# A change to a kernel

A Trainium2 kernel in raw Bass. Each change is traced through the code before it is run; then its result is given, and at the end why.

## The inputs

From the reference program:

~~~python
kernel_name = 'mk_prb_d1_jaxref_r4_5b2987'
~~~

The reference program's inputs, by name, type and shape:

~~~text
L0_attn_hidden_states: float32 [1, 2048, 1024]
L0_attn_in_proj_w: float32 [10304, 1024]
L0_attn_conv_weight: float32 [6144, 4]
L0_attn_conv_bias: float32 [6144]
L0_attn_dt_bias: float32 [64]
L0_attn_A_log: float32 [64]
L0_attn_D: float32 [64]
L0_attn_norm_weight: float32 [4096]
L0_attn_out_proj_w: float32 [1024, 4096]
L0_ffn_W_base: float32 [1024, 1024]
L0_ffn_b_base: float32 [1024]
L0_ffn_W_router: float32 [8, 1024]
L0_ffn_b_router: float32 [8]
L0_ffn_lora_A: float32 [8, 1024, 16]
L0_ffn_lora_B: float32 [8, 16, 1024]
~~~

## The kernel

This version passes the check below. Parts that the changes do not touch are left out, as marked.

~~~python
from contextlib import ExitStack
import concourse.bass as bass
from concourse import mybir
F32 = mybir.dt.float32
F16 = mybir.dt.float16
BF16 = mybir.dt.bfloat16
I32 = mybir.dt.int32
ALU = mybir.AluOpType
ACT = mybir.ActivationFunctionType
AX = mybir.AxisListType
P = 128
L = 2048
DM = 1024
KT = DM // P
H, HD, NS, G = 64, 64, 128, 8
HG = H // G
GC = HG * HD
XT = GC // P
TAPS = 4
NCT = XT + 2
NU = NCT + 4
ST = 512
NC = ST // P
CHUNKS = L // P
HALF = L // 2
STEPS = 2 * G
E, R = 8, 16
ER = E * R
AUX = H + E + ER
EPS = 1e-5
SCALE = 64.0
LN_POW = -0.5
OUT_POW2 = SCALE ** 4
A_DT, A_W, A_ELA, A_ETOT, A_NLA = range(5)
REC_D = 5 * NC * HG
REC_NW = REC_D + HG
REC_LA = REC_NW + XT
PARTS = 3
LAW = 32
REC = REC_LA + NC * LAW // 2
C_ID, C_LE, C_GT, C_NEG, C_HOT, C_K = 0, P, 2 * P, 3 * P, 4 * P, 4 * P + HG * P
CST = C_K + E
CW = NCT * (TAPS + 1)
def at_least(engine, sem, value):
    if isinstance(value, int) and value <= 0:
        return
    engine.wait_ge(sem, value)
def prologue(nc, ext, d, keep):
    xn, Wb, ident32, stage = keep["xn"], keep["W"], keep["ident32"], keep["stage"]
    ORDER = [2, 3, 0, 1]
    rows = [T * NC + c for T in ORDER for c in range(NC)]
    NF = KT + 3
    ring = lambda n: (n + SHIFT - NF) % RING
    order = [KT, KT + 1] + list(range(KT)) + [KT + 2]
    FIRST_SLOTS = NU + XT - NF
    TAKE, LOAD = 5, 3
    with ExitStack() as ctx:
        def sb(name, shape, dt=F32):
            return ctx.enter_context(nc.sbuf_tensor("p_" + name, shape, dt))
        def sem(name):
            return ctx.enter_context(nc.semaphore("p_" + name))
        xrow = sb("xrow", [P, 3, DM])
        xnrow = sb("xnrow", [P, 2, DM])
# ... lines 64 to 72 left out
        stats = sb("stats", [P, 2, 6])
        mv = sb("mv", [P, 2])
        veps = sb("veps", [P, 1])
        rstd = sb("rstd", [P, 1])
        mhalf = sb("mhalf", [P, 1])
# ... lines 78 to 90 left out
        part = sb("part", [P, PARTS, CHUNKS, H], BF16)
        rec = sb("rec", [P, 2 * STEPS, REC])
        zst = sb("zst", [P, GC])
        ps = [ctx.enter_context(nc.psum_tensor(f"p_ps{i}", [P, 512], F32)) for i in range(8)]
        PT, PA, PB, PH, PD = ps[0:2], ps[2], ps[3:5], ps[5], ps[6:8]
        s_cst = sem("cst")
        s_x = [sem("x0"), sem("x1"), sem("x2")]
        s_w = [sem(f"w{r}") for r in range(RING)]
        s_whi, s_wlo = sem("whi"), sem("wlo")
        s_init = sem("init")
        s_st, s_mv, s_ve, s_rs, s_xnr = sem("st"), sem("mv"), sem("ve"), sem("rs"), sem("xnr")
        s_tr, s_hi, s_lo = sem("tr"), sem("hi"), sem("lo")
        s_aux, s_auxs, s_sm, s_hw = sem("aux"), sem("auxs"), sem("sm"), sem("hw")
        s_ht, s_hh, s_hl = sem("ht"), sem("hh"), sem("hl")
        s_base, s_xb, s_or = sem("base"), sem("xb"), sem("or")
        s_o = [sem("o0"), sem("o1")]
        s_xd, s_z, s_rec = sem("xd"), sem("z"), sem("rec")
        s_dec, s_ddec, s_pdec = sem("dec"), sem("ddec"), sem("pdec")
        block = ctx.enter_context(nc.Block())
        NCST = 8
        @block.sync
        def _(sp):
            def x_row(i):
                sp.dma_start(xrow[:, i % 3, :], ext["x"][rows[i] * P:(rows[i] + 1) * P, :]).then_inc(s_x[i % 3], 16)
            x_row(0)
            sp.dma_start(cst[:], ext["cst"]).then_inc(s_cst, 16)
            for i, t in enumerate(("dt_bias", "b_router", "A_log", "D", "b_base")):
                dst = (bias_row[:, 0:H], bias_row[:, H:H + E], alog[:], dvec[:], bbase[:])[i]
                sp.dma_start(dst, ext[t].to_broadcast([P, dst.shape[1]])).then_inc(s_cst, 16)
            sp.dma_start(nwall[:], ext["norm_w"]).then_inc(s_cst, 16)
            sp.dma_start(keep["cw"][:], ext["conv"]).then_inc(s_cst, 16)
            x_row(1)
            srcs = [ext["w_base"][k] for k in range(KT)] + [ext["w_aux"][k] for k in range(2)] + [ext["lora_B"]]
            for n, q in enumerate(order):
                if n >= RING:
                    sp.wait_ge(s_wlo, n - RING + 1)
                sp.dma_start(stage[:, ring(n), 0:srcs[q].shape[1]], srcs[q]).then_inc(s_w[ring(n)], 16)
            x_row(2)
            sp.wait_ge(s_init, 1)
            for g in range(G):
                sp.dma_start(d["state"][g], zst[:]).then_inc(s_z, 16)
            for i in range(CHUNKS):
                sp.wait_ge(s_or, i + 1)
                r = rows[i]
                sp.dma_start(d["part_out"][r * P:(r + 1) * P, :], orow[:, i % 2, :]).then_inc(s_o[i % 2], 16)
                if i + 3 < CHUNKS:
                    x_row(i + 3)
                if i in (LOAD, TAKE + 1):
                    for q in range(RING) if i == LOAD else range(RING, 2 * RING):
                        if i == LOAD:
                            sp.wait_ge(s_wlo, NF)
                        else:
                            sp.wait_ge(keep["w_split"], q - RING + 1)
                        b = (q + SHIFT) % RING
                        sp.dma_start(stage[:, b, :], ext["w_proj"][0, q]).then_inc(keep["stage_full"][b], 16)
                if i % NC == NC - 1 and i // NC < 2:
                    t = i // NC
                    sp.wait_ge(s_lo, 2 * (i + 1))
                    sp.dma_start(d["xn"][t], xn[:, t].rearrange("p k h t -> p (k h t)")).then_inc(s_xd, 16)
            sp.wait_ge(s_rec, 1)
            sp.dma_start(d["rec"], rec[:]).then_inc(s_dec, 16)
            sp.wait_ge(s_dec, 16)
            sp.wait_ge(s_z, 16 * G)
            sp.wait_ge(s_xd, 32)
            for b in range(RING):
                sp.wait_ge(keep["stage_full"][b], 32)
            for b in range(2):
                sp.wait_ge(s_o[b], 16 * (CHUNKS // 2))
        def wview(q, h):
            return Wb[:, FIRST_SLOTS + q, h, 0:4 * AUX if KT <= q < KT + 2 else DM]
        @block.scalar
        def _(act):
            act.wait_ge(s_cst, 16 * NCST)
            nc.scalar.activation(expa[:], alog[:], ACT.Exp).then_inc(s_pdec, 1)
            def split(n):
                q = order[n]
                act.wait_ge(s_w[ring(n)], 16 * (n // RING + 1))
                w = wview(q, 0)
                nc.scalar.activation(w, stage[:, ring(n), 0:w.shape[1]], ACT.Copy, scale=SCALE).then_inc(s_whi, 1)
            for i in range(CHUNKS):
                T, c = i // NC, i % NC
                for b in range(2):
                    act.wait_ge(s_tr, 2 * i + b + 1)
                    if c == 0 and T >= 2:
                        act.wait_ge(s_base, 2 * NC * (T - 1))
                        act.wait_ge(s_xd, 16 * (T - 1))
                    nc.scalar.activation(xn[:, T % 2, 4 * b:4 * b + 4, 0, c * P:(c + 1) * P],
                                         PT[b][:].rearrange("p (k t) -> p k t", k=4), ACT.Copy).then_inc(s_hi, 1)
                if i == 0:
                    split(0)
                    split(1)
                act.wait_ge(s_aux, i + 1)
                if i:
                    act.wait_ge(s_hw, i)
                nc.scalar.activation(aux[:], PA[:, 0:AUX], ACT.Copy, scale=1.0 / SCALE).then_inc(s_auxs, 1)
                if i == 0:
                    for n in range(2, NF):
                        split(n)
                if i == TAKE:
                    for q in range(FIRST_SLOTS):
                        b = (q + SHIFT) % RING
                        act.wait_ge(keep["stage_full"][b], 16)
                        nc.scalar.activation(Wb[:, q, 0, :], stage[:, b, :], ACT.Copy, scale=SCALE).then_inc(keep["w_high"], 1)
                act.wait_ge(s_ht, i + 1)
                if i:
                    act.wait_ge(s_base, 2 * i)
                nc.scalar.activation(hwT[:, 0, :], PH[:, 0:P], ACT.Copy).then_inc(s_hh, 1)
            act.wait_ge(s_ddec, 1)
            nc.scalar.activation(tmp[:], tmp[:], ACT.Exp).then_inc(s_pdec, 1)
            act.wait_ge(s_pdec, 2)
            nc.scalar.activation(tmp[:], tmp[:], ACT.Ln, bias=onesf[:, 0:1]).then_inc(s_pdec, 1)
            for n, arr in enumerate((A_ELA, A_W, A_ETOT)):
                for b in range(2):
                    act.wait_ge(s_tr, 2 * CHUNKS + 2 * n + b + 1)
                    for s in range(2):
                        o = arr * NC * HG
                        dst = rec[:, :, o:o + NC * HG].rearrange("p (f g s) (c h) -> p f s g c h", f=2, s=2, h=HG)
                        last = nc.scalar.activation(
                            dst[:, b, s], PD[b][:].rearrange("p (s c g h) -> p s g c h", s=2, c=NC, h=HG)[:, s], ACT.Exp)
                    last.then_inc(s_hi, 1)
        @block.gpsimd
        def _(pool):
            nc.gpsimd.memset(mhalf[:], LN_POW).then_inc(s_init, 1)
            pool.wait_ge(s_init, 4)
            for i in range(CHUNKS):
                pool.wait_ge(s_ve, i + 1)
                nc.gpsimd.tensor_tensor(rstd[:], veps[:], mhalf[:], ALU.pow).then_inc(s_rs, 1)
        @block.vector
        def _(dve):
            chain = [0]
            s_c = keep["s_chain"]
            def link(ins):
                chain[0] += 1
                ins.then_inc(s_c, 1)
                dve.wait_ge(s_c, chain[0])
            nc.vector.memset(zst[:], 0.0).then_inc(s_init, 1)
            nc.vector.memset(keep["halo"][:], 0.0).then_inc(s_init, 1)
            link(nc.vector.memset(onesf[:], 1.0))
            dve.wait_ge(s_cst, 16 * NCST)
            nc.vector.tensor_copy(ident32[:], cst[:, C_ID:C_ID + P])
            nc.vector.tensor_copy(keep["ident16"][:], cst[:, C_ID:C_ID + P])
            nc.vector.tensor_copy(keep["identb"][:], cst[:, C_ID:C_ID + P])
            nc.vector.tensor_copy(keep["neg"][:], cst[:, C_NEG:C_NEG + P])
            nc.vector.memset(rec[:, :, REC_LA:REC], 0.0)
            link(nc.vector.tensor_copy(keep["hot"][:], cst[:, C_HOT:C_HOT + HG * P]))
            nc.vector.tensor_scalar(nwall[:], nwall[:], SCALE, None, ALU.mult).then_inc(s_init, 1)
            def split(n):
                q = order[n]
                dve.wait_ge(s_whi, n + 1)
                hi, lo = wview(q, 0), wview(q, 1)
                nc.vector.scalar_tensor_tensor(lo, stage[:, ring(n), 0:lo.shape[1]], SCALE, hi,
                                               op0=ALU.mult, op1=ALU.subtract).then_inc(s_wlo, 1)
            def norm(i):
                dve.wait_ge(s_x[i % 3], 16 * (i // 3 + 1))
                nc.vector.bn_stats(stats[:, 0, :], xrow[:, i % 3, 0:512])
                link(nc.vector.bn_stats(stats[:, 1, :], xrow[:, i % 3, 512:DM]))
                link(nc.vector.bn_aggr(mv[:], stats[:]))
                if i:
                    dve.wait_ge(s_rs, i)
                nc.vector.tensor_scalar(veps[:], mv[:, 1:2], EPS, None, ALU.add).then_inc(s_ve, 1)
                dve.wait_ge(s_rs, i + 1)
                if i >= 2:
                    dve.wait_ge(s_tr, 2 * (i - 1))
                nc.vector.tensor_scalar(xnrow[:, i % 2, :], xrow[:, i % 3, :], mv[:, 0:1], rstd[:, 0:1],
                                        ALU.subtract, ALU.mult).then_inc(s_xnr, 1)
            def low(i):
                T, c = i // NC, i % NC
                for b in range(2):
                    dve.wait_ge(s_hi, 2 * i + b + 1)
                    hl = xn[:, T % 2, 4 * b:4 * b + 4, :, c * P:(c + 1) * P]
                    nc.vector.tensor_tensor(hl[:, :, 1, :], PT[b][:].rearrange("p (k t) -> p k t", k=4),
                                            hl[:, :, 0, :], ALU.subtract).then_inc(s_lo, 1)
            norm(0)
            norm(1)
            low(0)
            split(0)
            split(1)
            for i in range(CHUNKS):
                dve.wait_ge(s_auxs, i + 1)
                nc.vector.tensor_tensor(dtraw[:, rows[i], :], aux[:, 0:H], bias_row[:, 0:H], ALU.add)
                link(nc.vector.tensor_tensor(gate[:], aux[:, H:H + E], bias_row[:, H:H + E], ALU.add))
                link(nc.vector.max(zs[:], gate[:]))
                src = zs[:]
# ... lines 274 to 289 left out
                nc.vector.tensor_tensor(hw[:].rearrange("p (e r) -> p e r", r=R),
                                        aux[:, H + E:AUX].rearrange("p (e r) -> p e r", r=R),
                                        gate[:].unsqueeze(2).to_broadcast([P, E, R]), ALU.mult).then_inc(s_hw, 1)
                if i >= 2:
                    dve.wait_ge(s_o[i % 2], 16 * (i // 2))
                nc.vector.tensor_tensor(orow[:, i % 2, :], xrow[:, i % 3, :], bbase[:], ALU.add).then_inc(s_xb, 1)
                if i == 0:
                    for n in range(2, NF):
                        split(n)
                dve.wait_ge(s_hh, i + 1)
                nc.vector.tensor_tensor(hwT[:, 1, :], PH[:, 0:P], hwT[:, 0, :], ALU.subtract).then_inc(s_hl, 1)
                if i + 1 < CHUNKS:
                    low(i + 1)
                if i + 2 < CHUNKS:
                    norm(i + 2)
                if i == TAKE:
                    for q in range(FIRST_SLOTS):
                        dve.wait_ge(keep["w_high"], q + 1)
                        nc.vector.scalar_tensor_tensor(Wb[:, q, 1, :], stage[:, (q + SHIFT) % RING, :], SCALE, Wb[:, q, 0, :],
                                                       op0=ALU.mult, op1=ALU.subtract).then_inc(keep["w_split"], 1)
                dve.wait_ge(s_xb, i + 1)
                for b in range(2):
# ... lines 312 to 314 left out
                last.then_inc(s_or, 1)
            nc.vector.scalar_tensor_tensor(tmp[:], dtraw[:], -1.0, dtraw[:], op0=ALU.mult, op1=ALU.min).then_inc(s_ddec, 1)
            dve.wait_ge(s_pdec, 3)
            link(nc.vector.scalar_tensor_tensor(dtraw[:], dtraw[:], 0.0, tmp[:], op0=ALU.max, op1=ALU.add))
            nc.vector.scalar_tensor_tensor(a_t[:], dtraw[:], -1.0, expa[:].unsqueeze(1).to_broadcast([P, CHUNKS, H]),
                                           op0=ALU.mult, op1=ALU.mult).then_inc(s_ddec, 1)
            def rec4(src, o, w, neg=None):
                dst = rec[:, :, o:o + NC * HG].rearrange("p (f g s) (c h) -> p f s g c h", f=2, s=2, h=HG)
                s4 = src.rearrange("p (f s c) (g h) -> p f s g c h", f=2, s=2, h=HG)
                for f in range(2):
                    for s in range(2):
                        nc.vector.tensor_scalar(dst[:, f, s], s4[:, f, s], w, None, ALU.mult)
# ... lines 327 to 333 left out
            for b in range(2):
                dve.wait_ge(s_hi, 2 * CHUNKS + b + 1)
                dve.wait_ge(s_tr, 2 * CHUNKS + b + 1)
                link(nc.vector.tensor_copy(la[:].rearrange("p c h -> p (c h)")[:, b * 512:(b + 1) * 512], PD[b][:]))
                nc.vector.tensor_scalar(la[:, 0, 0:1], la[:, 0, 0:1], 1.0, None, ALU.mult).then_inc(s_ddec, 1)
            dve.wait_ge(s_ddec, 4)
            rec4(la[:], A_NLA * NC * HG, -1.0)
# ... lines 341 to 349 left out
                s4 = part[:, n].rearrange("p (f s c) (g h) -> p f s g c h", f=2, s=2, h=HG)
                for f in range(2):
                    for s in range(2):
                        last = nc.vector.tensor_copy(recb[:, f, s, :, :, n, :], s4[:, f, s])
            link(last)
            dve.wait_ge(s_hi, 2 * CHUNKS + 6)
            nc.vector.tensor_copy(cnt[:, 0:1], cnt[:, 1:2]).then_inc(s_rec, 1)
        @block.tensor
        def _(pe):
            pe.wait_ge(s_init, 4)
            def transposes(i):
                for b in range(2):
                    pe.wait_ge(s_xnr, i + 1)
                    if i:
                        pe.wait_ge(s_lo, 2 * (i - 1) + b + 1)
                    for k in range(4):
                        last = nc.tensor.transpose(PT[b][:, k * P:(k + 1) * P], xnrow[:, i % 2, (4 * b + k) * P:(4 * b + k + 1) * P], ident32[:])
                    last.then_inc(s_tr, 1)
            def three(out, lhs, rhs, first, stop):
                for n, (a, b) in enumerate(((0, 0), (0, 1), (1, 0))):
                    last = nc.tensor.matmul(out, lhs(a), rhs(b), start=first and n == 0, stop=stop and n == 2)
                return last
            transposes(0)
            for i in range(CHUNKS):
                T, c = i // NC, i % NC
                pe.wait_ge(s_lo, 2 * (i + 1))
                def xl(k):
                    return lambda h: xn[:, T % 2, k, h, c * P:(c + 1) * P]
                if i == 0:
                    pe.wait_ge(s_wlo, 2)
                else:
                    pe.wait_ge(s_auxs, i)
                for k in range(KT):
                    last = three(PA[:, 0:AUX], xl(k),
                                 lambda h: Wb[:, FIRST_SLOTS + KT + k // 4, h, (k % 4) * AUX:(k % 4 + 1) * AUX], k == 0, k == KT - 1)
                last.then_inc(s_aux, 1)
                if i + 1 < CHUNKS:
                    transposes(i + 1)
                if i:
                    pe.wait_ge(s_or, i)
                for b in range(2):
                    for k in range(KT):
                        if i == 0 and b == 0:
                            pe.wait_ge(s_wlo, 3 + k)
                        three(PB[b][:], xl(k), lambda h: Wb[:, FIRST_SLOTS + k, h, b * 512:(b + 1) * 512], k == 0, False)
                    if b == 0:
                        pe.wait_ge(s_hw, i + 1)
                        if i:
                            pe.wait_ge(s_hl, i)
                        nc.tensor.transpose(PH[:, 0:P], hw[:], ident32[:]).then_inc(s_ht, 1)
                pe.wait_ge(s_hl, i + 1)
                if i == 0:
                    pe.wait_ge(s_wlo, NF)
                for b in range(2):
                    three(PB[b][:], lambda h: hwT[:, h, :], lambda h: Wb[:, FIRST_SLOTS + KT + 2, h, b * 512:(b + 1) * 512],
                          False, True).then_inc(s_base, 1)
            pe.wait_ge(s_ddec, 2)
            for n, mat in enumerate((cst[:, C_LE:C_LE + P], cst[:, C_GT:C_GT + P], onesf[:])):
                for b in range(2):
                    if n:
                        pe.wait_ge(s_hi, 2 * CHUNKS + 2 * (n - 1) + b + 1)
                    if n == 1:
                        pe.wait_ge(s_ddec, 3 + b)
                    nc.tensor.matmul(PD[b][:], mat, a_t[:].rearrange("p c h -> p (c h)")[:, b * 512:(b + 1) * 512],
                                     start=True, stop=True).then_inc(s_tr, 1)
OUT_SLOTS = [NU + n for n in range(XT)]
SPLITS = {(0, 0, 1): OUT_SLOTS[:2], (0, 1, 0): OUT_SLOTS[2:], (0, 2, 1): [0, 1], (0, 3, 0): [2, 3],
          (0, 3, 1): [4], (1, 0, 1): [5, 6], (1, 1, 0): [7], (1, 1, 1): [8, 9]}
SILU_MID, SILU_END = {1: [0, 1], 2: [3, 4], 3: [5, 6, 7]}, {1: [2]}
STREAM = [q for key in sorted(SPLITS) for q in SPLITS[key]]
NSTREAM = len(STREAM)
RING = 3
SHIFT = (NSTREAM - NU) % RING
FIRST_USES = [sum((q + SHIFT) % RING == r for q in range(NU)) for r in range(RING)]
STEP_USES = [len(range(r, NSTREAM, RING)) for r in range(RING)]
def loads_into(ring, j, b):
    return FIRST_USES[ring] + j * STEP_USES[ring] + b // RING + 1
def entries_back(b):
    return RING if b >= RING else b + NSTREAM - max(x for x in range(NSTREAM) if x % RING == b)
FILL = (1, 1, 1, 2)
HALVES = sum(FILL)
def units_done(c, place):
    first = c * HALVES + sum(FILL[:place])
    return [h // 2 for h in range(first, first + FILL[place]) if h % 2]
def main_loop(nc, ext, d, keep):
    xn, W, ident32, stage = keep["xn"], keep["W"], keep["ident32"], keep["stage"]
    ident16, identb, neg, hot, cw, halo = (keep[k] for k in ("ident16", "identb", "neg", "hot", "cw", "halo"))
    with ExitStack() as ctx:
        def sb(name, shape, dt=F32):
            return ctx.enter_context(nc.sbuf_tensor("m_" + name, shape, dt))
        def sem(name):
            return ctx.enter_context(nc.semaphore("m_" + name))
# ... lines 442 to 464 left out
        sumsq, var, rstd, mhalf = norms[:, 0:2], norms[:, 2:4], norms[:, 4:6], norms[:, 6:7]
        ps = [ctx.enter_context(nc.psum_tensor(f"m_ps{i}", [P, 512], F32)) for i in range(8)]
# ... lines 467 to 474 left out
        rec_full = [sem("rec_full0"), sem("rec_full1")]
# ... lines 476 to 494 left out
        def record(s, n, c):
            o = (n * NC + c) * HG
            return rec[:, s, o:o + HG]
        def heads(ap):
            return ap.rearrange("p (h q) -> p h q", q=HD)
        def per_head(row):
            return row.unsqueeze(2).to_broadcast([P, HG, HD])
        def splits_before(j, q):
            return NU + j * NSTREAM + STREAM.index(q) + 1
        def steps(engine, body):
            body(0, False)
            with engine.Fori(1, STEPS - 1) as j:
                body(j, False)
            body(STEPS - 1, True)
        @block.sync
        def _(sp):
            def weights(n, src, ring, back):
                at_least(sp, w_split, n - back + 1)
                sp.dma_start(stage[:, ring, :], src).then_inc(stage_full[ring], 16)
            def record_in(s, j):
                if not (isinstance(j, int) and j == 0):
                    at_least(sp, z_split, 8 * j - NC * (1 - s))
                sp.dma_start(rec[:, s, :], d["rec"][:, bass.ds(2 * j + s, 1), :]).then_inc(rec_full[s], 16)
            def state_load(j, g):
                at_least(sp, st_done, 8 * (j - 1) + 1)
                sp.dma_start(state_in[:], d["state"][bass.ds(g, 1), :, :].rearrange("a p c -> p (a c)")).then_inc(state_full, 16)
# ... lines 521 to 529 left out
            def stream(j, g, gnext, lo, hi):
                for b in range(lo, hi):
                    q = STREAM[b]
                    src = (ext["w_out"][bass.ds(g, 1), q - NU] if q >= NU else ext["w_proj"][bass.ds(gnext, 1), q])
                    weights(NU + j * NSTREAM + b, src.rearrange("a p n -> p (a n)"), b % RING,
                            entries_back(b))
# ... lines 536 to 589 left out
        def _(act):
# ... lines 591 to 605 left out
            def unit_out(v, q, k):
                act.wait_ge(proj_done, NU * v + q + 1)
                if q < NCT:
                    at_least(act, conv_done, NCT * v + q - 1)
                    nc.scalar.activation(raw[:, q % 2, TAPS - 1:], p_proj[q % 2][:], ACT.Copy,
                                         scale=1.0 / SCALE).then_inc(proj_evac, 1)
                else:
                    at_least(act, z_done, NC * (v - 1) + q - NCT + 1)
                    nc.scalar.activation(sg[:, q - NCT, :], p_proj[q % 2][:], ACT.Copy,
                                         scale=1.0 / SCALE).then_inc(proj_evac, 1)
            def gate_silu(v, q):
                act.wait_ge(proj_evac, NU * v + q + 1)
                nc.scalar.activation(sg[:, q - NCT, :], sg[:, q - NCT, :], ACT.Silu).then_inc(sg_ready, 1)
            def silu(v, vp, q):
                if q >= NCT:
                    gate_silu(v, q)
                    return
                act.wait_ge(conv_done, NCT * v + q + 1)
                if q < XT:
                    if q == 0:
                        at_least(act, xtr_done, NC * (v - 1))
                    nc.scalar.activation(xT[:, vp, q, :], conv[:, q % 2, :], ACT.Silu).then_inc(silu_done, 1)
                else:
                    nc.scalar.activation(conv[:, q % 2, :], conv[:, q % 2, :], ACT.Silu).then_inc(silu_done, 1)
                    act.wait_ge(silu_done, NCT * v + q + 1)
                    if q == XT:
                        at_least(act, inter_done, NC * (v - 1))
                        at_least(act, misc_done, NC * (v - 1))
                    nc.scalar.activation(bc[:, vp, q - XT, 0, :], conv[:, q % 2, :], ACT.Copy).then_inc(bc_high, 1)
            def state_high(k, src):
                at_least(act, inter_done, k)
                nc.scalar.activation(st16[:, 0, :], src, ACT.Copy).then_inc(st_high, 1)
            def decay_exps(k, s, c, b):
                act.wait_ge(dec_done, 2 * k + b + 1)
                if b == 0:
                    at_least(act, g_split, k)
                for h in range(4):
                    i = 4 * b + h
                    last = nc.scalar.activation(dec[:, i, :], p_dec[:, h * P:(h + 1) * P], ACT.Exp,
                                                bias=record(s, A_NLA, c)[:, i:i + 1])
                last.then_inc(exp_done, 1)
            def la_out(v, vp):
                act.wait_ge(la_tr, v + 1)
                at_least(act, dec_done, 2 * NC * (v - 1))
                nc.scalar.activation(laT[:, vp, :], p_la, ACT.Copy).then_inc(la_ready, 1)
            def weights_high(j, s, c, place, last):
                for q in SPLITS.get((s, c, place), []):
                    if q >= NU or not last:
                        b = STREAM.index(q)
                        split_high(j, NU + j * NSTREAM + b, q, b % RING, loads_into(b % RING, j, b))
# ... lines 656 to 668 left out
            for q in (NCT, NCT + 1):
                gate_silu(0, q)
            act.wait_ge(rec_full[0], 16)
            decay_exps(0, 0, 0, 0)
            def body(j, last):
                for s in range(2):
                    ahead = not (last and s == 1)
                    v = 2 * j + s
                    for c in range(NC):
                        k = 8 * j + NC * s + c
                        units = lambda place: units_done(c, place) if ahead else []
                        silus = lambda which: which.get(c, []) if ahead else []
                        if c == NC - 1 and ahead:
                            la_out(v + 1, 1 - s)
                        act.wait_ge(xtr_done, k + 1)
                        at_least(act, z_split, k)
                        nc.scalar.activation(xs[:], p_x[:], ACT.Copy).then_inc(xs_ready, 1)
                        act.wait_ge(misc_done, k + 1)
                        at_least(act, snew_done, k)
                        nc.scalar.activation(bs16[:], p_bs, ACT.Copy).then_inc(misc_evac, 1)
                        act.wait_ge(dtx_done, k + 1)
                        at_least(act, intra_done, k)
                        nc.scalar.activation(dx16[:, 0, :], dtx[:], ACT.Copy).then_inc(dx_high, 1)
# ... lines 692 to 707 left out
                        if not (last and s == 1 and c == NC - 1):
                            act.wait_ge(st_done, k + 1)
                            if s == 1 and c == NC - 1:
                                act.wait_ge(state_full, 16 * (j + 2))
                                state_high(k + 1, state_in[:])
                            else:
                                state_high(k + 1, state[:])
                        for q in units(2):
                            unit_out(v + 1, q, k)
                        act.wait_ge(y_done, k + 1)
                        at_least(act, ztr_done, k)
                        nc.scalar.activation(z16[:, 1, :], y[:], ACT.Square, accum_out=sumsq[:, c % 2:c % 2 + 1]).then_inc(sq_done, 1)
                        act.wait_ge(z_done, k + 1)
                        nc.scalar.activation(z16[:, 0, :], xs[:], ACT.Copy).then_inc(z_high, 1)
                        weights_high(j, s, c, 1, last)
                        for q in silus(SILU_END):
                            silu(v + 1, (s + 1) % 2, q)
                        if c == NC - 1 and ahead:
                            act.wait_ge(rec_full[1 - s], 16 * (j + 1) if s == 0 else 16 * (j + 2))
                        if c < NC - 1 or ahead:
                            decay_exps(k + 1, s if c < NC - 1 else 1 - s, (c + 1) % NC, 0)
                        for q in units(3):
                            unit_out(v + 1, q, k)
            steps(act, body)
        @block.gpsimd
        def _(pool):
            nc.gpsimd.memset(mhalf, LN_POW).then_inc(mhalf_ready, 1)
            pool.wait_ge(mhalf_ready, 1)
            def body(j, last):
                for s in range(2):
                    for c in range(NC):
                        k = 8 * j + NC * s + c
                        if c == 0:
                            pool.wait_ge(rec_full[s], 16 * (j + 1))
                        pool.wait_ge(dx_split, k + 1)
                        nc.gpsimd.tensor_tensor(heads(dtx[:]), heads(dtx[:]), per_head(record(s, A_W, c)),
                                                ALU.mult).then_inc(wx_done, 1)
                        nc.gpsimd.tensor_tensor(heads(xs[:]), heads(xs[:]), per_head(rec[:, s, REC_D:REC_D + HG]),
                                                ALU.mult).then_inc(skip_done, 1)
                        pool.wait_ge(var_done, k + 1)
                        at_least(pool, acc_done, 2 * (k - 1))
                        nc.gpsimd.tensor_tensor(rstd[:, c % 2:c % 2 + 1], var[:, c % 2:c % 2 + 1], mhalf,
                                                ALU.pow).then_inc(rstd_done, 1)
            steps(pool, body)
        @block.vector
        def _(dve):
            def split_low(q, ring, n):
                dve.wait_ge(w_high, n + 1)
                sc = SCALE if q < NU else rec[:, 0, REC_NW + q - NU:REC_NW + q - NU + 1]
                nc.vector.scalar_tensor_tensor(W[:, q, 1, :], stage[:, ring, :], sc, W[:, q, 0, :],
                                               op0=ALU.mult, op1=ALU.subtract).then_inc(w_split, 1)
            def weights_low(j, s, c, place, last):
                for q in SPLITS.get((s, c, place), []):
                    if q >= NU or not last:
                        b = STREAM.index(q)
                        split_low(q, b % RING, NU + j * NSTREAM + b)
            def group_constants(j):
                at_least(dve, conv_done, 2 * NCT * j)
                g = j % G
                nc.vector.tensor_copy(cwg[:], cw[:, bass.ds(g * CW, CW)]).then_inc(cw_ready, 1)
                dve.wait_ge(cw_ready, j + 1)
            def convolve(j, s, q):
# ... lines 770 to 780 left out
                nc.vector.tensor_copy(r[:, 0:n], carried).then_inc(halo_in, 1)
                nc.vector.tensor_scalar(a, r[:, n:n + ST], w(n), w(TAPS), ALU.mult, ALU.add).then_inc(conv_step, 1)
                dve.wait_ge(halo_in, NCT * v + q + 1)
                for t in range(n - 1, -1, -1):
# ... lines 785 to 789 left out
            def bc_low(v, vp, q):
                dve.wait_ge(bc_high, 2 * v + q - XT + 1)
                nc.vector.tensor_tensor(bc[:, vp, q - XT, 1, :], conv[:, q % 2, :], bc[:, vp, q - XT, 0, :],
                                        ALU.subtract).then_inc(bc_split, 1)
            def state_low(k, src):
                dve.wait_ge(st_high, k + 1)
                nc.vector.tensor_tensor(st16[:, 1, :], src, st16[:, 0, :], ALU.subtract).then_inc(st_split, 1)
            def zt_out(k):
                dve.wait_ge(ztr_done, k + 1)
                at_least(dve, out_done, 2 * k)
                nc.vector.tensor_copy(zT16[:], p_zT).then_inc(zt_evac, 1)
            def add_out(k, b, s, c):
                dve.wait_ge(out_done, 2 * k + b + 1)
                if b == 0:
                    dve.wait_ge(rstd_done, k + 1)
                o = acc[:, s, c, b * 512:(b + 1) * 512]
                nc.vector.scalar_tensor_tensor(o, p_out[:], rstd[:, c % 2:c % 2 + 1], o, op0=ALU.mult,
                                               op1=ALU.add).then_inc(acc_done, 1)
            group_constants(0)
            for q in range(NU):
# ... lines 810 to 817 left out
            def body(j, last):
                for s in range(2):
# ... lines 820 to 822 left out
                    for c in range(NC):
# ... lines 824 to 826 left out
                        if c == 0:
                            dve.wait_ge(rec_full[s], 16 * (j + 1))
                            if s == 1 and ahead:
                                group_constants(j + 1)
                        dve.wait_ge(xs_ready, k + 1)
                        at_least(dve, wx_split, k)
                        nc.vector.tensor_tensor(heads(dtx[:]), heads(xs[:]), per_head(record(s, A_DT, c)),
                                                ALU.mult).then_inc(dtx_done, 1)
                        dve.wait_ge(dx_high, k + 1)
                        nc.vector.tensor_tensor(dx16[:, 1, :], dtx[:], dx16[:, 0, :], ALU.subtract).then_inc(dx_split, 1)
                        dve.wait_ge(inter_done, k + 1)
                        at_least(dve, sq_done, k)
# ... lines 839 to 860 left out
                        nc.vector.tensor_tensor(heads(state[:]), heads(src[:]), per_head(record(s, A_ETOT, c)),
                                                ALU.mult).then_inc(st_scaled, 1)
                        for q in units_done(c - 1, 3) if ahead and c else []:
                            if q < NCT:
                                convolve(nj, ns, q)
                        dve.wait_ge(snew_done, k + 1)
                        dve.wait_ge(st_scaled, k + 1)
                        nc.vector.tensor_tensor(state[:], state[:], p_v[:], ALU.add).then_inc(st_done, 1)
                        if not first:
                            add_out(k - 1, 1, ps_, pc)
# ... lines 871 to 874 left out
                        dve.wait_ge(ydx_done, k + 1)
                        nc.vector.tensor_tensor(y[:], y[:], p_y[:], ALU.add).then_inc(y_done, 1)
                        if c == 0:
                            dve.wait_ge(sg_ready, NC * v + 2)
# ... lines 879 to 881 left out
                        nc.vector.scalar_tensor_tensor(xs[:], y[:], SCALE, sg[:, c, :], op0=ALU.mult,
                                                       op1=ALU.mult).then_inc(z_done, 1)
                        dve.wait_ge(sq_done, k + 1)
                        at_least(dve, rstd_done, k - 1)
                        nc.vector.tensor_scalar(var[:, c % 2:c % 2 + 1], sumsq[:, c % 2:c % 2 + 1], OUT_POW2 / GC,
                                                EPS * OUT_POW2, ALU.mult, ALU.add).then_inc(var_done, 1)
                        dve.wait_ge(z_high, k + 1)
                        nc.vector.tensor_tensor(z16[:, 1, :], xs[:], z16[:, 0, :], ALU.subtract).then_inc(z_split, 1)
                        for q in units_done(c, 0) + units_done(c, 1) + units_done(c, 2) if ahead else []:
                            if q < NCT:
# ... lines 892 to 900 left out
        def _(pe):
            def three(out, lhs, rhs, first, stop):
                for n, (a, b) in enumerate(((0, 0), (0, 1), (1, 0))):
                    last = nc.tensor.matmul(out, lhs(a), rhs(b), start=first and n == 0, stop=stop and n == 2)
                return last
            def half_unit(v, vp, h, ready):
                q, part = h // 2, h % 2
                out = p_proj[q % 2][:]
                if part == 0:
                    at_least(pe, proj_evac, NU * v + q - 1)
                    at_least(pe, w_split, ready(min(q, NCT) if q < NCT else NU - 1))
                for k in range(4 * part, 4 * part + 4):
                    if q < NCT:
                        last = three(out, lambda x: W[:, q, x, k * P:(k + 1) * P], lambda x: xn[:, vp, k, x, :],
                                     k == 0, k == KT - 1)
                    else:
                        t = (q - NCT) * P
                        last = three(out, lambda x: xn[:, vp, k, x, t:t + P],
                                     lambda x: W[:, NCT + k // 2, x, (k % 2) * 512:(k % 2 + 1) * 512],
                                     k == 0, k == KT - 1)
                if part:
                    last.then_inc(proj_done, 1)
            def out_half(k, b, fresh=None):
                at_least(pe, acc_done, 2 * k + b)
                for i in range(XT):
                    if fresh is not None:
                        pe.wait_ge(w_split, splits_before(fresh, NU + i))
                    last = three(p_out[:], lambda x: zT16[:, x, i, :],
                                 lambda x: W[:, NU + i, x, b * 512:(b + 1) * 512], i == 0, i == XT - 1)
                last.then_inc(out_done, 1)
            def gated_transposes(k):
                pe.wait_ge(z_split, k + 1)
                for x in range(2):
                    for i in range(XT):
                        last = nc.tensor.transpose(p_zT[:, x, i, :], z16[:, x, i * P:(i + 1) * P], ident16[:])
                last.then_inc(ztr_done, 1)
            def la_transpose(v, s, arrived):
                pe.wait_ge(rec_full[s], arrived)
                at_least(pe, g_done, NC * v - 1)
                nc.tensor.transpose(p_la, rec[:, s, REC_LA:REC].bitcast(BF16), identb[:]).then_inc(la_tr, 1)
            def decays(k, v, s, c, b):
                if b == 0 and c == 0:
                    pe.wait_ge(la_ready, v + 1)
                at_least(pe, exp_done, 2 * k + b)
                nc.tensor.matmul(p_dec[:], identb[:], neg[:].unsqueeze(1).to_broadcast([P, 4, P]), start=True, stop=False)
                rows = slice(c * LAW, (c + 1) * LAW)
                for h in range(4):
                    i = 4 * b + h
                    last = nc.tensor.matmul(p_dec[:, h * P:(h + 1) * P], hot[rows, i * P:(i + 1) * P], laT[rows, s, :],
                                            start=False, stop=h == 3)
                last.then_inc(dec_done, 1)
# ... lines 952 to 955 left out
            def body(j, last_step):
                for s in range(2):
# ... lines 958 to 961 left out
                    for c in range(NC):
                        k = 8 * j + NC * s + c
                        first = isinstance(k, int) and k == 0
                        t = slice(c * P, (c + 1) * P)
                        def fill(place, lo=0, hi=9):
                            if ahead:
                                h0 = c * HALVES + sum(FILL[:place])
                                for h in range(h0 + lo, h0 + min(FILL[place], hi)):
                                    if h == 0:
                                        at_least(pe, xn_full[1 - s], 16 * ((j if s == 0 else j + 1) // G))
                                    half_unit(v + 1, 1 - s, h, ready)
                        if c == NC - 1 and ahead:
                            la_transpose(v + 1, 1 - s, 16 * (j + 1) if s == 0 else 16 * (j + 2))
                        if c == 0:
                            pe.wait_ge(silu_done, NCT * v + XT)
                        at_least(pe, zt_evac, k - 1)
                        for i in range(XT):
                            last = nc.tensor.transpose(p_x[:, i * P:(i + 1) * P], xT[:, s, i, t], ident32[:])
                        last.then_inc(xtr_done, 1)
                        if c == 0:
                            pe.wait_ge(bc_split, 2 * (v + 1))
                        if c == NC - 1 and ahead:
# ... lines 984 to 998 left out
                            gated_transposes(k - 1)
                        fill(1)
                        if not first:
                            pe.wait_ge(zt_evac, k)
                            out_half(k - 1, 0, j if s == 0 and c == 1 else None)
                        pe.wait_ge(t_done, k + 1)
                        pe.wait_ge(wx_split, k + 1)
                        three(p_v[:], lambda x: bs16[:, x, :], lambda x: wx16[:, x, :], True, True).then_inc(snew_done, 1)
                        fill(2)
                        if not first:
                            out_half(k - 1, 1)
                        pe.wait_ge(g_split, k + 1)
                        pe.wait_ge(dx_split, k + 1)
                        at_least(pe, y_done, k)
                        for h in range(HG):
                            o = slice(h * HD, (h + 1) * HD)
                            last = three(p_y[:, o], lambda x: g16[:, x, h, :], lambda x: dx16[:, x, o], True, True)
                        last.then_inc(intra_done, 1)
                        if c < NC - 1:
                            decays(k + 1, v, s, c + 1, 0)
                        elif ahead:
                            decays(k + 1, v + 1, 1 - s, 0, 0)
                        fill(3)
            steps(pe, body)
            gated_transposes(STEPS * 8 - 1)
            pe.wait_ge(zt_evac, STEPS * 8)
            for b in range(2):
                out_half(STEPS * 8 - 1, b)
def layer(nc, ext, out):
    d = {
        "xn": nc.dram_tensor("xn_scratch", [2, P, KT * 2 * ST], F16).ap(),
        "rec": nc.dram_tensor("rec_scratch", [P, 2 * STEPS, REC], F32).ap(),
        "state": nc.dram_tensor("state_scratch", [G, P, GC], F32).ap(),
        "part_out": nc.dram_tensor("part_scratch", [L, DM], F32).ap(),
        "out": out,
    }
    with ExitStack() as ctx:
        def sb(name, shape, dt=F32):
            return ctx.enter_context(nc.sbuf_tensor(name, shape, dt))
        keep = {
# ... lines 1039 to 1048 left out
            "s_chain": ctx.enter_context(nc.semaphore("s_chain")),
            "stage_full": [ctx.enter_context(nc.semaphore(f"stage_full{r}")) for r in range(RING)],
            "w_high": ctx.enter_context(nc.semaphore("w_high")),
            "w_split": ctx.enter_context(nc.semaphore("w_split")),
# ... lines 1053 to 1055 left out
def kernel(**inputs):
# ... lines 1057 to 1060 left out
    I = H * HD
    w = a["attn_in_proj_w"]
    def k_major(rows):
        return rows.T.reshape(KT, P, -1).transpose(1, 0, 2)
# ... lines 1065 to 1098 left out
    ext = {k[3:]: nc.dram_tensor(k, v.shape, mybir.dt.from_np(v.dtype), kind="ExternalInput").ap() for k, v in arrays.items()}
    out = nc.dram_tensor("out_0", (L, DM), F32, kind="ExternalOutput").ap()
# ... lines 1101 to 1104 left out
~~~

## The check

Each version is built for the chip and then run in the instruction-level simulator with its race detector on. The run must end, and the outputs must be finite and agree with the reference within bounds. A version can fail by a data race, a semaphore race, a deadlock, NaN or inf, wrong values, a read of memory that it has not written, or a refusal by the build. The simulator fills memory that was never written with NaN and refuses most reads of bytes that still belong to an earlier tile.

## Change 1, to the kernel above

~~~diff
--- before.py
+++ after.py
@@ -97,7 +97,7 @@
         s_x = [sem("x0"), sem("x1"), sem("x2")]
         s_w = [sem(f"w{r}") for r in range(RING)]
         s_whi, s_wlo = sem("whi"), sem("wlo")
-        s_init = sem("init")
+        s_init, s_mh = sem("init"), sem("mh")
         s_st, s_mv, s_ve, s_rs, s_xnr = sem("st"), sem("mv"), sem("ve"), sem("rs"), sem("xnr")
         s_tr, s_hi, s_lo = sem("tr"), sem("hi"), sem("lo")
         s_aux, s_auxs, s_sm, s_hw = sem("aux"), sem("auxs"), sem("sm"), sem("hw")
@@ -210,8 +210,8 @@
                     last.then_inc(s_hi, 1)
         @block.gpsimd
         def _(pool):
-            nc.gpsimd.memset(mhalf[:], LN_POW).then_inc(s_init, 1)
-            pool.wait_ge(s_init, 4)
+            nc.gpsimd.memset(mhalf[:], LN_POW).then_inc(s_mh, 1)
+            pool.wait_ge(s_mh, 1)
             for i in range(CHUNKS):
                 pool.wait_ge(s_ve, i + 1)
                 nc.gpsimd.tensor_tensor(rstd[:], veps[:], mhalf[:], ALU.pow).then_inc(s_rs, 1)
@@ -226,6 +226,21 @@
             nc.vector.memset(zst[:], 0.0).then_inc(s_init, 1)
             nc.vector.memset(keep["halo"][:], 0.0).then_inc(s_init, 1)
             link(nc.vector.memset(onesf[:], 1.0))
+            def norm(i):
+                dve.wait_ge(s_x[i % 3], 16 * (i // 3 + 1))
+                nc.vector.bn_stats(stats[:, 0, :], xrow[:, i % 3, 0:512])
+                link(nc.vector.bn_stats(stats[:, 1, :], xrow[:, i % 3, 512:DM]))
+                link(nc.vector.bn_aggr(mv[:], stats[:]))
+                if i:
+                    dve.wait_ge(s_rs, i)
+                nc.vector.tensor_scalar(veps[:], mv[:, 1:2], EPS, None, ALU.add).then_inc(s_ve, 1)
+                dve.wait_ge(s_rs, i + 1)
+                if i >= 2:
+                    dve.wait_ge(s_tr, 2 * (i - 1))
+                nc.vector.tensor_scalar(xnrow[:, i % 2, :], xrow[:, i % 3, :], mv[:, 0:1], rstd[:, 0:1],
+                                        ALU.subtract, ALU.mult).then_inc(s_xnr, 1)
+            norm(0)
+            norm(1)
             dve.wait_ge(s_cst, 16 * NCST)
             nc.vector.tensor_copy(ident32[:], cst[:, C_ID:C_ID + P])
             nc.vector.tensor_copy(keep["ident16"][:], cst[:, C_ID:C_ID + P])
@@ -240,19 +255,6 @@
                 hi, lo = wview(q, 0), wview(q, 1)
                 nc.vector.scalar_tensor_tensor(lo, stage[:, ring(n), 0:lo.shape[1]], SCALE, hi,
                                                op0=ALU.mult, op1=ALU.subtract).then_inc(s_wlo, 1)
-            def norm(i):
-                dve.wait_ge(s_x[i % 3], 16 * (i // 3 + 1))
-                nc.vector.bn_stats(stats[:, 0, :], xrow[:, i % 3, 0:512])
-                link(nc.vector.bn_stats(stats[:, 1, :], xrow[:, i % 3, 512:DM]))
-                link(nc.vector.bn_aggr(mv[:], stats[:]))
-                if i:
-                    dve.wait_ge(s_rs, i)
-                nc.vector.tensor_scalar(veps[:], mv[:, 1:2], EPS, None, ALU.add).then_inc(s_ve, 1)
-                dve.wait_ge(s_rs, i + 1)
-                if i >= 2:
-                    dve.wait_ge(s_tr, 2 * (i - 1))
-                nc.vector.tensor_scalar(xnrow[:, i % 2, :], xrow[:, i % 3, :], mv[:, 0:1], rstd[:, 0:1],
-                                        ALU.subtract, ALU.mult).then_inc(s_xnr, 1)
             def low(i):
                 T, c = i // NC, i % NC
                 for b in range(2):
@@ -260,8 +262,6 @@
                     hl = xn[:, T % 2, 4 * b:4 * b + 4, :, c * P:(c + 1) * P]
                     nc.vector.tensor_tensor(hl[:, :, 1, :], PT[b][:].rearrange("p (k t) -> p k t", k=4),
                                             hl[:, :, 0, :], ALU.subtract).then_inc(s_lo, 1)
-            norm(0)
-            norm(1)
             low(0)
             split(0)
             split(1)
@@ -356,7 +356,7 @@
             nc.vector.tensor_copy(cnt[:, 0:1], cnt[:, 1:2]).then_inc(s_rec, 1)
         @block.tensor
         def _(pe):
-            pe.wait_ge(s_init, 4)
+            pe.wait_ge(s_init, 3)
             def transposes(i):
                 for b in range(2):
                     pe.wait_ge(s_xnr, i + 1)
@@ -678,8 +678,6 @@
                         k = 8 * j + NC * s + c
                         units = lambda place: units_done(c, place) if ahead else []
                         silus = lambda which: which.get(c, []) if ahead else []
-                        if c == NC - 1 and ahead:
-                            la_out(v + 1, 1 - s)
                         act.wait_ge(xtr_done, k + 1)
                         at_least(act, z_split, k)
                         nc.scalar.activation(xs[:], p_x[:], ACT.Copy).then_inc(xs_ready, 1)
@@ -714,6 +712,12 @@
                                 state_high(k + 1, state[:])
                         for q in units(2):
                             unit_out(v + 1, q, k)
+                        if c == NC - 2 and ahead:
+                            la_out(v + 1, 1 - s)
+                        if c == NC - 1 and ahead:
+                            act.wait_ge(rec_full[1 - s], 16 * (j + 1) if s == 0 else 16 * (j + 2))
+                        if c < NC - 1 or ahead:
+                            decay_exps(k + 1, s if c < NC - 1 else 1 - s, (c + 1) % NC, 0)
                         act.wait_ge(y_done, k + 1)
                         at_least(act, ztr_done, k)
                         nc.scalar.activation(z16[:, 1, :], y[:], ACT.Square, accum_out=sumsq[:, c % 2:c % 2 + 1]).then_inc(sq_done, 1)
@@ -722,10 +726,6 @@
                         weights_high(j, s, c, 1, last)
                         for q in silus(SILU_END):
                             silu(v + 1, (s + 1) % 2, q)
-                        if c == NC - 1 and ahead:
-                            act.wait_ge(rec_full[1 - s], 16 * (j + 1) if s == 0 else 16 * (j + 2))
-                        if c < NC - 1 or ahead:
-                            decay_exps(k + 1, s if c < NC - 1 else 1 - s, (c + 1) % NC, 0)
                         for q in units(3):
                             unit_out(v + 1, q, k)
             steps(act, body)
@@ -970,8 +970,6 @@
                                     if h == 0:
                                         at_least(pe, xn_full[1 - s], 16 * ((j if s == 0 else j + 1) // G))
                                     half_unit(v + 1, 1 - s, h, ready)
-                        if c == NC - 1 and ahead:
-                            la_transpose(v + 1, 1 - s, 16 * (j + 1) if s == 0 else 16 * (j + 2))
                         if c == 0:
                             pe.wait_ge(silu_done, NCT * v + XT)
                         at_least(pe, zt_evac, k - 1)
@@ -1005,6 +1003,12 @@
                         pe.wait_ge(wx_split, k + 1)
                         three(p_v[:], lambda x: bs16[:, x, :], lambda x: wx16[:, x, :], True, True).then_inc(snew_done, 1)
                         fill(2)
+                        if c == NC - 2 and ahead:
+                            la_transpose(v + 1, 1 - s, 16 * (j + 1) if s == 0 else 16 * (j + 2))
+                        if c < NC - 1:
+                            decays(k + 1, v, s, c + 1, 0)
+                        elif ahead:
+                            decays(k + 1, v + 1, 1 - s, 0, 0)
                         if not first:
                             out_half(k - 1, 1)
                         pe.wait_ge(g_split, k + 1)
@@ -1014,10 +1018,6 @@
                             o = slice(h * HD, (h + 1) * HD)
                             last = three(p_y[:, o], lambda x: g16[:, x, h, :], lambda x: dx16[:, x, o], True, True)
                         last.then_inc(intra_done, 1)
-                        if c < NC - 1:
-                            decays(k + 1, v, s, c + 1, 0)
-                        elif ahead:
-                            decays(k + 1, v + 1, 1 - s, 0, 0)
                         fill(3)
             steps(pe, body)
             gated_transposes(STEPS * 8 - 1)
~~~

### Trace

1. Hunks in order.
- `s_mh` is added.
- Pool increments and waits `s_mh` in place of `s_init` (was 4).
- `norm` with `norm(0)`, `norm(1)` moves before the `s_cst` wait on DVE (`stats`, `mv`, `veps`, `xnrow`). The old definition and calls go.
- PE waits `s_init` 3.
- ACT: `la_out` moves from the start of c=3 to after `units(2)` at c=2. `decay_exps(k+1, .., 0)` and its `rec_full` wait move before the `y_done` wait.
- PE: `la_transpose` moves to after `fill(2)` at c=2, and `decays(k+1, .., 0)` moves before `out_half(k-1, 1)`.

2. Is `s_init` 3 reachable and sufficient? Its printed increments are now zst (1), halo (2) and nwall (3), all on DVE. The nwall multiply follows `link(...hot...)`, so 3 covers `ident32`. SP's wait for 1 now means zst itself. PE's threshold matches.

3. Does Pool lose cover? It reads `veps` and `mhalf` and writes `rstd`. `s_mh` 1 covers the memset and `s_ve` i+1 covers `veps`. The other tensors behind the old 4 are not Pool's operands.

4. Can early `norm` hang or read unwritten bytes? `s_x[0]` and `s_x[1]` reach 16 from `x_row(0)` and `x_row(1)`, issued with no SP wait before them. `s_rs` 1 and 2 need only `s_ve` 1 and 2, since Pool no longer waits for nwall. The `s_tr` wait starts at i=2. No cst tensor is read. Had Pool kept `s_init` 4, DVE would block in `norm(0)`; the new semaphore removes that cycle.

5. Same-engine hazards: both `bn_stats` precede a link, `bn_aggr` is linked, and `rstd` arrives through `s_rs`. `chain` counts in emission order, so later link values still match. `low(0)` now follows nwall directly but waits `s_hi`, which follows `s_tr`, and PE has passed `s_init` 3 by then. That closes.

6. Does `decays(k+1, .., 0)` overwrite `p_dec` too soon? It waits `exp_done` 2(k+1): 2 at k=0, 128 at k=63, so both halves of chunk k have been read. ACT's second half of chunk k is in omitted lines. After `state_high` only the b=0 call is printed, so b=1 lies before it and depends on nothing PE now issues later.

7. Does ACT overwrite `dec` early? The b=0 call waits `g_split` k+1, after DVE's product of chunk k. It also waits `dec_done` 2k+3, which PE gives after `fill(2)`; ACT has finished `units(2)` by then. PE's next `out_half(k-1, 1)` needs `acc_done` only, so DVE's `add_out(k-1, 1)` can advance even if `g_split` were behind it. No cycle.

8. Does `la_transpose` at c=2 ask for something later? With argument v+1 it waits `g_done` 4(v+1)-1 = 4v+3. At k=4v+2 that is k+1, the current chunk; formerly it was the preceding one. The first case is k=2, value 3; at v=30 it is k=122, value 123. Would DVE produce it only after `add_out(k-1, 1)`, which needs PE's `out_half(k-1, 1)`? The product is omitted. ACT's printed tail after `state_high` has no g conversion, so any high-half conversion is before its `st_done` wait, and DVE gives `st_done` before that `add_out`. A product behind DVE's `state_low` would already block the old order; one between that `add_out` and `state_low` is not ruled out by the printed lines.

9. Is `p_la`'s bank free? Its allocation is omitted. If it shares with `p_bs` and g, `t_done` k+1 was passed before `p_v`, and `g_done` k+1 covers the current g. Before c=3 PE writes only `p_dec`, `p_out`, `p_y`, `p_proj`, then `p_x`. The guard at c=3 is partly omitted, but it still comes later than the new `la_out`.

10. `laT`: `la_out(v+1, 1-s)` waits `dec_done` 8v, so all decays of v-1, the prior user of that slot, are done. The c=3 `decays` waits `la_ready` v+2, given at c=2.

11. Does the record arrive by c=2? `record_in(1, j)` needs `z_split` 8j. `record_in(0, j+1)` needs 8j+4, reached before c=2 of s=1 through the preceding chunk's `z_split`. The calls in the SP queue are omitted. A `record_in(1, j)` behind a load waiting for step j's (0,2,1) split would cycle through ACT's `la_out`, but no printed line shows one.

12. At the last step with s=1, `ahead` is false: no `la_transpose`, no `la_out`, and at c=3 no further decays on either side. The counts pair. ACT and PE gain the same `rec_full` thresholds as before.

13. The riskiest new access is the `p_la` write at c=2. It is closed by `at_least(pe, g_done, NC * v - 1)`, whose value rises to the current chunk. The unseen SP order is the remaining doubt. The forecast is a pass.

Verdict before the run: it passes the check (chance of passing: 80 in 100).

### Result

The version passed the check.

## Why change 1 passed

A near version failed with a semaphore race:

~~~text
SemaphoreRace: Pool (I-386) waits for semaphore $115 p_init >= 1, which can be met by Pool (I-384) (incremented it to 1) and also by DVE (I-420) (incremented it to 2), DVE (I-421) (incremented it to 3): on hardware the wait may pass after either.
~~~

From that version to this one (the hunks that bear on the fault; 2 others are left out):

~~~diff
--- before.py
+++ after.py
@@ -98,5 +98,5 @@
         s_w = [sem(f"w{r}") for r in range(RING)]
         s_whi, s_wlo = sem("whi"), sem("wlo")
-        s_init = sem("init")
+        s_init, s_mh = sem("init"), sem("mh")
         s_st, s_mv, s_ve, s_rs, s_xnr = sem("st"), sem("mv"), sem("ve"), sem("rs"), sem("xnr")
         s_tr, s_hi, s_lo = sem("tr"), sem("hi"), sem("lo")
@@ -211,6 +211,6 @@
         @block.gpsimd
         def _(pool):
-            nc.gpsimd.memset(mhalf[:], LN_POW).then_inc(s_init, 1)
-            pool.wait_ge(s_init, 1)
+            nc.gpsimd.memset(mhalf[:], LN_POW).then_inc(s_mh, 1)
+            pool.wait_ge(s_mh, 1)
             for i in range(CHUNKS):
                 pool.wait_ge(s_ve, i + 1)
@@ -227,4 +227,19 @@
             nc.vector.memset(keep["halo"][:], 0.0).then_inc(s_init, 1)
             link(nc.vector.memset(onesf[:], 1.0))
+            def norm(i):
+                dve.wait_ge(s_x[i % 3], 16 * (i // 3 + 1))
+                nc.vector.bn_stats(stats[:, 0, :], xrow[:, i % 3, 0:512])
+                link(nc.vector.bn_stats(stats[:, 1, :], xrow[:, i % 3, 512:DM]))
+                link(nc.vector.bn_aggr(mv[:], stats[:]))
+                if i:
+                    dve.wait_ge(s_rs, i)
+                nc.vector.tensor_scalar(veps[:], mv[:, 1:2], EPS, None, ALU.add).then_inc(s_ve, 1)
+                dve.wait_ge(s_rs, i + 1)
+                if i >= 2:
+                    dve.wait_ge(s_tr, 2 * (i - 1))
+                nc.vector.tensor_scalar(xnrow[:, i % 2, :], xrow[:, i % 3, :], mv[:, 0:1], rstd[:, 0:1],
+                                        ALU.subtract, ALU.mult).then_inc(s_xnr, 1)
+            norm(0)
+            norm(1)
             dve.wait_ge(s_cst, 16 * NCST)
             nc.vector.tensor_copy(ident32[:], cst[:, C_ID:C_ID + P])
@@ -357,5 +357,5 @@
         @block.tensor
         def _(pe):
-            pe.wait_ge(s_init, 4)
+            pe.wait_ge(s_init, 3)
             def transposes(i):
                 for b in range(2):
~~~

The place most likely to break was Pool's startup wait. With `norm(0)` now ahead of the work that gives the last `s_init` increment, Pool can no longer wait for 4: DVE waits in `norm(0)` for `s_rs` 1, which only Pool gives. That 4 would hang is derived from the code, not run.

The near version lowered the wait to `pool.wait_ge(s_init, 1)` while zst, halo and nwall on DVE increment the same semaphore. The message states the rule: the wait "can be met by Pool (I-384)" and "also by DVE (I-420)", so it does not prove that the `mhalf` memset is complete. The pass gives the memset its own semaphore: `.then_inc(s_mh, 1)` and `pool.wait_ge(s_mh, 1)`. Nothing else printed increments `s_mh`, so 1 means `mhalf` is written. `s_ve` covers `veps`.

PE's `pe.wait_ge(s_init, 3)` equals the full count of the remaining increments. SP's `sp.wait_ge(s_init, 1)` is met first by zst, the first DVE increment, ahead of halo and nwall in the same engine's order.

The decay reordering holds by `exp_done`, `g_split` and `dec_done`. The early `la_transpose` rests on `g_done`, whose producer is left out; the pass supports it in the simulator only.

On a chip. No chip run of this version is shown, and a pass in the simulator leaves that open.

The trace in hindsight. The forecast was right. Steps 2 to 4 decided it: the `s_init` total of 3, the private `s_mh`, and the cycle that a kept 4 would make. They did not name the race that a shared wait for 1 would cause. Step 12 limits "no further decays on either side" to c=3, which is right: at the last step with s=1, c = 0 to 2 still issue `decays` and `decay_exps`. Recounted: `exp_done` 2 at k=0 and 128 at k=63, `g_done` 3 and 123. Steps 6, 8, 9 and 11 rested partly on left-out lines; the result settles their doubts about cycles and `p_la` in the simulator only.

To carry over. When an engine's first work moves ahead of a shared startup semaphore's last increment, check each lowered wait: provided that no increment it counts waits for the waiting engine's own later work, it meets no semaphore race if it takes the full remaining count, leaves uncounted only increments that are ordered after the wait or after the increments it counts, or uses a semaphore that only its producer increments.
